# Masked cross-attention residual, then shared and routed mixture-of-experts feed-forward layers

A Trainium2 kernel in raw Bass, and a series of changes to it. Each change is traced through the code, then its result is given.

The kernel builds one `Queue` per engine and sorts its items by a time number, so each engine runs its items in that order and semaphores alone order engines against each other. For each of 16 head groups ("units"), PE projects Q and K, SP stores half-precision parts to `prt`, and `load_unit` brings them back into one of three `QK` buffers with mask rows added. `scores_max` finds row maxima, `place` writes their negatives as two more Q rows, and `attend` computes exponentials and the product with V. `finish_unit` reads the sums back, inverts them on DVE, spreads them through `recs` into `RB`, and adds the result to `X` on Pool. The later part normalises `X`, routes tokens, and runs the shared and the routed experts.

## The inputs

The reference program's inputs, by name, type and shape:

~~~text
x: float32 [8, 256, 512]
ctx_2048: float32 [8, 256, 512]
mask_Bx1x2048_fk1: float32 [8, 1, 512]
L0_xattn_Wq: float32 [256, 256]
L0_xattn_bq: float32 [256]
L0_xattn_Wk: float32 [256, 256]
L0_xattn_bk: float32 [256]
L0_xattn_Wv: float32 [256, 256]
L0_xattn_bv: float32 [256]
L0_ffn_router_w: float32 [8, 512]
L0_ffn_shared_gate: float32 [352, 512]
L0_ffn_shared_up: float32 [352, 512]
L0_ffn_shared_down: float32 [512, 352]
L0_ffn_w_gate: float32 [8, 352, 512]
L0_ffn_w_up: float32 [8, 352, 512]
L0_ffn_w_down: float32 [8, 512, 352]
~~~

## The kernel

This version passes the check below. Parts that the changes do not touch are left out, as marked.

~~~python
import concourse.bass as bass
from concourse import mybir
from contextlib import ExitStack
F32 = mybir.dt.float32
BF = mybir.dt.bfloat16
HF = mybir.dt.float16
U32 = mybir.dt.uint32
I32 = mybir.dt.int32
ALU = mybir.AluOpType
ACT = mybir.ActivationFunctionType
AX = mybir.AxisListType
B = 8
T = 512
NU = 16
NG = 32
NE = 8
NTILE = 39
NP = 20
NPRE = 3
NX = 53
QP = (0, 1, 0)
KP = (0, 0, 1)
NK = 55
IT = 1 / 8
IW = (128, 128, 96)
class Queue:
    def __init__(self):
        self.items = []
    def at(self, when, emit):
        self.items.append((when, len(self.items), emit))
    def run(self, eng):
        for _, _, emit in sorted(self.items, key=lambda x: x[:2]):
            emit(eng)
class Chain:
    def __init__(self, sem):
        self.sem, self.n = sem, 0
    def step(self, eng, ins):
        ins.then_inc(self.sem, 1)
        self.n += 1
        eng.wait_ge(self.sem, self.n)
def xattn_moe(nc, x, ctx, mask, maskc, wqkv, bqk, bv, sg, su, sd, we, out):
    prt = nc.dram_tensor("scr_parts", (NU, 2, 8, 48, T), HF, kind="Internal").ap()
    auxq = nc.dram_tensor("scr_auxq", (B, 5, T), HF, kind="Internal").ap()
    auxk = nc.dram_tensor("scr_auxk", (B, 7, T), HF, kind="Internal").ap()
    usc = nc.dram_tensor("scr_u", (NU, 2, 128, T), F32, kind="Internal").ap()
    recs = nc.dram_tensor("scr_recs", (NU, 128, 32), F32, kind="Internal").ap()
    xs = nc.dram_tensor("scr_xs", (256 * NP, T), BF, kind="Internal").ap()
    ys = nc.dram_tensor("scr_ys", (128 * NTILE, T), BF, kind="Internal").ap()
    stack = ExitStack()
    with stack:
        def sb(name, shape, dt):
            return stack.enter_context(nc.sbuf_tensor(name, shape, dt))
        def sem(name):
            return stack.enter_context(nc.semaphore(name))
        X = sb("X", [128, 16, T], F32)
        ident = sb("ident", [128, 128], F32)
        identb = sb("identb", [128, 128], BF)
        SW = sb("SW", [128, 4384], F32)
# ... lines 59 to 62 left out
        BIG = sb("BIG", [128, 8, 4352], BF)
        big = BIG[:, :, :].rearrange("p e n -> p (e n)")
        QK = big[:, 0:12288].bitcast(HF).rearrange("p (a b c d) -> p a b c d", a=3, b=2, c=4)
        identh = big[:, 12288:12416].bitcast(HF)
        SQ = big[:, 13312:15360].bitcast(F32).rearrange("p (a t) -> p a t", a=2)
        SQW = big[:, 15360:17408].bitcast(F32).rearrange("p (i k c) -> p i k c", i=2, k=2)
        OO = big[:, 17408:17664].bitcast(F32)
        late = big[:, 24576:34816].bitcast(F32)
        VT = late[:, 0:4096].rearrange("p (a b c d) -> p a b c d", a=2, b=4, c=16)
        FB = late[:, 4096:5120].rearrange("p (a t) -> p a t", a=2)
        E = sb("E", [128, 4, 4, T], F32)
        CT = sb("CT", [128, 2, 2, T], F32)
        XN = sb("XN", [128, 2, 2, T], F32)
        WP = sb("WP", [128, 3072], F32)
        WQ = WP[:, 0:1536].rearrange("p (a b c) -> p a b c", a=3, b=2)
        PT = WP[:, 1536:2560].bitcast(HF).rearrange("p (a b c) -> p a b c", a=2, b=2)
        ML = sb("ML", [128, 2, 4, T], F32)
        MB, U, A = ML[:, 0, 0:2, :], ML[:, 0, 2:4, :], ML[:, 1, 0:2, :]
# ... lines 81 to 84 left out
        TM = sb("TM", [128, B, 32], F32)
        zero = sb("zero", [128, 1], F32)
        few = big[:, 17664:17792].bitcast(F32)
        SQA = few[:, 0:4].rearrange("p (a k) -> p a k", a=2)
        NQK, BB, PW, IQ, KN = few[:, 4:8], few[:, 8:12], few[:, 12:16], few[:, 16:18], few[:, 18:20]
        COL = few[:, 20:36].rearrange("p (a k) -> p a k", a=2)
        mhalf = sb("mhalf", [128, 4], F32)
        MX = sb("MX", [128, 2, 16], F32)
        NMP = sb("NMP", [128, 2, 4, 8], HF)
        NT = sb("NT", [8, 2, T], HF)
        SM = sb("SM", [128, 32], F32)
        RC = sb("RC", [128, 32], F32)
        ST6 = sb("ST6", [128, 4, 6], F32)
        MV = sb("MV", [128, 4, 2], F32)
        VE = sb("VE", [128, 4], F32)
        R0 = sb("R0", [128, 4], F32)
        RT = sb("RT", [128, 4], F32)
        RR = sb("RR", [128, 2, 4], F32)
        NMR = sb("NMR", [128, 2, 4], F32)
# ... lines 104 to 107 left out
        SL = sb("SL", [128, 2, 16], U32)
        ET = sb("ET", [128, NTILE], I32)
        PS = stack.enter_context(nc.psum_tensor("PS", [128, 8, T], F32))
        AVB = 7
        ef = E[:, :, :, :].rearrange("p a b c -> p (a b c)")
        MK = ef[:, 1536:1568]
        Z = ef[:, 1568:1664].rearrange("p (k t) -> p k t", k=3)
        ZP = ef[:, 1664:1760].bitcast(HF).rearrange("p (r k t) -> p r k t", r=2, k=3)
        yT = [E[:, b, :, :] for b in range(4)]
        TH = WP[:, 2048:3072].rearrange("p (a n) -> p a n", a=2)
        Y = [CT[:, :, :, :].rearrange("p a b n -> p (a b) n"), XN[:, :, :, :].rearrange("p a b n -> p (a b) n")]
        YBF = [YB0[:, 0:4, :], YB0[:, 4:8, :]] + [ML[:, 0, 2 * i:2 * i + 2, :].rearrange("p a t -> p (a t)").bitcast(BF)
                                                  .rearrange("p (a t) -> p a t", a=4) for i in range(2)]
        HS = WP[:, 0:2048].rearrange("p (r a n) -> p r a n", r=2, a=2)
# ... lines 122 to 133 left out
        LG = table([T], rows=8)
        LT, LE = table([4, 8]), table([4, 8])
        LM, LS = table([4]), table([4])
        EQ = table([4, 8])
        OH = [table([16, 8]), table([16, 8])]
        MM, PF, TT, S0, S1, PO = (table([16, 8]) for _ in range(6))
        CM = late[:, at[0] - 512:at[0] - 512 + 8 * NTILE].rearrange("p (a b) -> p a b", b=8)
        NI = table([8], I32)
        TC, I0, I1, BX = (table([8]) for _ in range(4))
        SF = table([16])
        EF = table([NTILE])
# ... lines 145 to 148 left out
        XS = [cf[:, 1024 * i:1024 * i + 1024].rearrange("p (a n) -> p a n", a=2) for i in range(2)]
        XT = [cf[:, 2048 + 1024 * i:3072 + 1024 * i].rearrange("p (k n) -> p k n", k=4) for i in range(2)]
        YS = [xf[:, 1024 * i:1024 * i + 1024].rearrange("p (a n) -> p a n", a=2) for i in range(2)]
        HT = [xf[:, 2048 + 768 * i:2816 + 768 * i].rearrange("p (k n) -> p k n", k=3) for i in range(2)]
        HE = E[:, 2, 0, 0:384].bitcast(BF).rearrange("p (a n) -> p a n", a=2)
        GB = E[:, 0, 0:4, :].rearrange("p a t -> p (a t)").bitcast(BF).rearrange("p (a t) -> p a t", a=8)
        def qb(u):
            return (u % 3 - 1) % 3
        s = {n: sem(n) for n in (
            "we", "fill", "fz", "tr", "M", "rt", "sc", "yb", "xt", "xte", "g2", "th2", "h2", "d2", "de2", "ga", "hp", "ht", "hte",
            "w1", "w2", "tm", "fr0", "fr1", "pt0", "pt1",
            "w", "sw", "msk", "ax", "axw", "id", "vt1", "cst", "nm", "av",
            "rp", "rc", "mp", "mc", "oo", "sw2", "sqa", "bal0", "knd", "krd", "krr", "bal",
            "ave", "vs", "sr", "rr", "rw", "rb", "a", "lnA", "lnP", "lnB", "xn",
            "dch", "pch", "gu", "te", "th", "h", "lg", "dn", "de", "ba", "y", "le", "rx", "out")}
        s_x = [sem(f"x{i}") for i in range(B)]
        s_ct = [sem(f"ct{i}") for i in range(2)]
        s_mb = [sem(f"mb{i}") for i in range(2)]
        s_pw = [sem(f"pw{i}") for i in range(2)]
        s_ld = [sem(f"ld{i}") for i in range(3)]
        s_nl = [sem(f"nl{i}") for i in range(2)]
        s_u = [sem(f"u{i}") for i in range(2)]
        s_ua = [sem(f"ua{i}") for i in range(2)]
        s_ys = [sem(f"ys{i}") for i in range(2)]
        s_xs = [sem(f"xs{i}") for i in range(2)]
        s_g = [sem(f"gth{i}") for i in range(8)]
        pe, act, dve, pool, sp = (Queue() for _ in range(5))
        dch, pch = Chain(s["dch"]), Chain(s["pch"])
        ring, mring = [], []
        for g in range(NG):
            for st in range(4):
                for jj in range(2):
                    ring.append((g / 2 + (st + .5 * jj) * IT, ("x", g, st, jj)))
                    for a in range(2):
                        mring.append((g / 2 - 1 + (st + .1 + .5 * jj + .01 * a) * IT, ("s", g, st, jj, a)))
            ring.append((g / 2 - 1 + 5.75 * IT, ("n", g)))
# ... lines 185 to 196 left out
        NRING, NMX = len(ring), len(mring)
        def slot(name):
            return 3 + 2 * (zi[name] % 2)
        def take_slot(e, name):
            if zi[name] >= 2:
                e.wait_ge(s["rc"], zi[name] - 1)
        def take_bank(e, name):
            if yi[name] >= 3:
                e.wait_ge(s["mc"], yi[name] - 2)
        def load_x(b):
            return lambda e: e.dma_start(X[:, 2 * b:2 * b + 2, :], x[b].rearrange("(o p) t -> p o t", p=128))\
# ... lines 208 to 210 left out
        def load_mask(e, b):
            e.dma_start(MB[:, b % 2, :], mask[b:b + 1, :].broadcast_to([128, T])).then_inc(s_mb[b % 2], 16)
        def load_one(e):
            load_x(1)(e)
            load_source(e, 1)
            load_mask(e, 1)
        def sp_setup(e):
# ... lines 218 to 224 left out
            e.dma_start(WQ[:, 2, :, :], wqkv[:, 2]).then_inc(s["w2"], 16)
            e.dma_start(bvB[:, :], bv.broadcast_to([128, 256])).then_inc(s["cst"], 16)
            e.dma_start(smc[:, :], maskc).then_inc(s["cst"], 16)
            load_one(e)
        def fill_slots(i):
            def f(e):
                if i == 0:
                    e.wait_ge(s["fz"], 1)
                e.dma_start(xs[256 * i:256 * i + 256].rearrange("(a p) t -> p a t", p=128), YB0[:, 0:2, :])\
                    .then_inc(s["fill"], 16)
# ... lines 235 to 237 left out
        def load_tm(e):
            m8 = mask.rearrange("b (c t) -> b c t", t=32)
            for b in range(B):
                e.dma_start(TM[:, b, :], m8[b:b + 1].broadcast_to([8, 16, 32])).then_inc(s["tm"], 16)
        sp.at(0.3, load_tm)
        for b in range(2, B):
# ... lines 244 to 254 left out
        def pool_setup(e):
            e.memset(mhalf[:, :], -0.5)
            e.memset(PW[:, 0:2], -0.25)
            e.memset(PW[:, 2:4], 0.25)
            e.memset(OO, 1.0).then_inc(s["oo"], 1)
            e.memset(zero[:, :], 0.0)
            e.memset(identh, 0.0).then_inc(s["id"], 1)
# ... lines 262 to 275 left out
            e.wait_ge(s["id"], 8)
            e.tensor_scalar(rev8[:, :], iotaf[:, 0:8], -1.0, 8.0, ALU.mult, ALU.add).then_inc(s["id"], 1)
            e.memset(VT[:, :, :, :, 16:32], 1.0).then_inc(s["vt1"], 1)
            e.memset(YB0[:, 0:2, :], 0.0).then_inc(s["fz"], 1)
        pool.at(-20, pool_setup)
        def aux_store(e):
            e.wait_ge(s["ax"], 1)
            def q_row(r, p, k):
                e.dma_start(auxq[:, r, :].rearrange("b (c t) -> b c t", t=32), ZP[:, p, k, :]).then_inc(s["axw"], 16)
            def k_row(r, p):
                e.dma_start(auxk[:, r, :].rearrange("b (c t) -> b c t", t=32), ZP[:, p, 2, :]).then_inc(s["axw"], 16)
            q_row(0, 0, 0)
            q_row(1, 1, 0)
            q_row(2, 0, 1)
            q_row(3, 1, 1)
            q_row(4, 0, 1)
            k_row(2, 0)
            k_row(3, 0)
            k_row(4, 1)
            e.dma_start(auxk[:, 0:2, :].rearrange("b r t -> b (r t)"), ef[0:8, 0:512].bitcast(HF))\
                .then_inc(s["axw"], 16)
            e.dma_start(auxk[:, 5:7, :].rearrange("b r t -> b (r t)"), ef[0:8, 512:1024].bitcast(HF))\
                .then_inc(s["axw"], 16)
        pool.at(-12.5, aux_store)
        def dve_aux(e):
            e.memset(ef[0:8, 0:512].bitcast(HF), 32000.0)
            e.memset(ef[0:8, 512:1024].bitcast(HF), 32768.0)
            e.wait_ge(s["msk"], 16)
            e.tensor_scalar(Z[:, 0, :], MK[:, :], -1.0, 32000.0, ALU.add, ALU.mult)
            e.tensor_scalar(Z[:, 1, :], MK[:, :], 32000.0, None, ALU.mult)
            dch.step(e, e.tensor_scalar(Z[:, 2, :], MK[:, :], -1.0, 32000.0, ALU.add, ALU.mult))
            dch.step(e, e.tensor_copy(ZP[:, 0, :, :], Z[:, :, :]))
            e.tensor_tensor(ZP[:, 1, :, :], Z[:, :, :], ZP[:, 0, :, :], ALU.subtract).then_inc(s["ax"], 1)
        dve.at(-10.8, dve_aux)
        def norm(n, tA, tP, tB, tN):
            k = 2 if n < 8 else 4
            x0 = 2 * n if n < 8 else 4 * (n - 8)
            def stage_a(e):
# ... lines 314 to 323 left out
                dch.step(e, ins)
                e.tensor_scalar(VE[:, 0:k], MV[:, 0:k, 1], 1e-5, None, ALU.add).then_inc(s["lnA"], 1)
            def stage_p(e):
                e.wait_ge(s["lnA"], n + 1)
# ... lines 328 to 341 left out
            def normalise(e):
                e.wait_ge(s["lnB"], n + 1)
                if n < 8:
                    if n >= 2:
                        e.wait_ge(s["rp"], zi["q", 2 * n - 3, 1] + 1)
                    dst = XN[:, n % 2, :, :]
                else:
# ... lines 349 to 352 left out
                    elif n == 8:
                        e.wait_ge(s["mp"], yi["v", 15, 1] + 1)
                        e.wait_ge(s["rp"], zi["k", 15, 1] + 1)
                    else:
                        e.wait_ge(s["rp"], zi["q", 15, 1] + 1)
                    dst = Y[n % 2]
                for i in range(k):
# ... lines 360 to 366 left out
        DA = .2 * IT
        def weight_norms():
            name = ("w",)
            bank = yi[name] % 3
            def squares(e):
                e.wait_ge(s["w"], 32)
                e.activation(SQW[:, 0, :, :], WQ[:, 0, :, :], ACT.Square)
                e.wait_ge(s["w1"], 16)
                e.activation(SQW[:, 1, :, :], WQ[:, 1, :, :], ACT.Square).then_inc(s["sw2"], 1)
            act.at(-15, squares)
            def mm(e):
                e.wait_ge(s["sw2"], 1)
                e.wait_ge(s["oo"], 1)
                for i in range(2):
                    for o in range(2):
                        for kt in range(2):
                            ins = e.matmul(PS[:, bank, 2 * i + o:2 * i + o + 1], SQW[:, i, kt, 128 * o:128 * o + 128],
                                           OO[:, 0:1], start=(kt == 0), stop=(kt == 1))
                ins.then_inc(s["mp"], 1)
            pe.at(when_at[name], mm)
            def fetch(e):
                e.wait_ge(s["mp"], yi[name] + 1)
                dch.step(e, e.tensor_copy(NQK, PS[:, bank, 0:4]))
                e.tensor_tensor(BB, bqkc[:, :], bqkc[:, :], ALU.mult)
                e.tensor_scalar(NQK[:, 0:2], NQK[:, 0:2], 131072.0, None, ALU.mult).then_inc(s["mc"], 1)
            dve.at(when_at[name] + DA, fetch)
            def base_q(e):
                e.wait_ge(s["mc"], yi[name] + 1)
                pch.step(e, e.tensor_scalar(BB, BB, 512.0, None, ALU.mult))
                pch.step(e, e.tensor_tensor(IQ, NQK[:, 0:2], BB[:, 0:2], ALU.add))
                pch.step(e, e.tensor_scalar(IQ, IQ, 1e-30, None, ALU.max))
                pch.step(e, e.tensor_tensor(IQ, IQ, PW[:, 0:2], ALU.pow))
                pch.step(e, e.tensor_scalar(IQ, IQ, 8.0, None, ALU.mult))
            pool.at(when_at[name] + .3 * IT, base_q)
        def balance(b):
            name = ("f", b)
            bank = yi[name] % 3
            r8, bq, sk, bk = (COL[:, b % 2, 2 * i:2 * i + 2] for i in range(4))
            def squares(e):
                e.wait_ge(s_ct[b % 2], 16 * (b // 2 + 1))
                if b >= 2:
                    e.wait_ge(s["mp"], yi["f", b - 2] + 1)
                for kt in range(2):
                    ins = e.activation(SQ[:, kt, :], CT[:, b % 2, kt, :], ACT.Square,
                                       accum_out=SQA[:, b % 2, kt:kt + 1])
                ins.then_inc(s["sqa"], 1)
            act.at(-14 if b == 0 else when_at[name] - 1.2 * IT, squares)
            def mm(e):
                take_bank(e, name)
                e.wait_ge(s["sqa"], b + 1)
                for kt in range(2):
                    ins = e.matmul(PS[:, bank, 0:1], OO, SQA[:, b % 2, kt:kt + 1], start=(kt == 0), stop=(kt == 1))
                ins.then_inc(s["mp"], 1)
            pe.at(when_at[name], mm)
            def fetch(e):
                e.wait_ge(s["mp"], yi[name] + 1)
                if b:
                    e.wait_ge(s["krd"], b)
                e.tensor_tensor(KN, NQK[:, 2:4], PS[:, bank, 0:1].broadcast_to([128, 2]), ALU.mult)\
                    .then_inc(s["mc"], 1)
            dve.at(when_at[name] + DA, fetch)
            def ratio(e):
                e.wait_ge(s["mc"], yi[name] + 1)
                if b >= 2:
                    e.wait_ge(s["rc"], zi["k", 2 * b - 3, 1] + 1)
                pch.step(e, e.tensor_tensor(KN, KN, BB[:, 2:4], ALU.add))
                pch.step(e, e.tensor_scalar(KN, KN, 1e-30, None, ALU.max))
                pch.step(e, e.tensor_tensor(KN, KN, PW[:, 2:4], ALU.pow))
                e.tensor_tensor(r8, KN, IQ, ALU.mult).then_inc(s["krd"], 1)
            pool.at(when_at[name] + .31 * IT, ratio)
            def invert(e):
                e.wait_ge(s["krd"], b + 1)
                e.reciprocal(sk, r8).then_inc(s["krr"], 1)
            dve.at(when_at[name] + .6 * IT, invert)
            def columns(e):
                e.wait_ge(s["krr"], b + 1)
                e.tensor_tensor(bq, bqkc[:, 0:2], r8, ALU.mult)
                pch.step(e, e.tensor_scalar(sk, sk, 256.0, None, ALU.mult))
                e.tensor_tensor(bk, bqkc[:, 2:4], sk, ALU.mult).then_inc(s["bal"], 1)
            pool.at(when_at[name] + .32 * IT, columns)
        def project_qk(w, i):
            b, o = w // 2, w % 2
            def half(h):
                name = ("qk"[i], w, h)
                cols = slice(256 * h, 256 * h + 256)
                def mm(e):
                    take_slot(e, name)
                    if h == 0:
                        if i == 0:
                            e.wait_ge(s["xn"], b + 1)
                        else:
                            e.wait_ge(s_ct[b % 2], 16 * (b // 2 + 1))
                        if w == 0:
                            e.wait_ge(s["w1"], 16) if i else e.wait_ge(s["w"], 32)
                    for kt in range(2):
                        src = XN[:, b % 2, kt, cols] if i == 0 else CT[:, b % 2, kt, cols]
                        ins = e.matmul(PS[:, slot(name), 0:256], WQ[:, i, kt, 128 * o:128 * o + 128], src,
                                       start=(kt == 0), stop=(kt == 1))
                    ins.then_inc(s["rp"], 1)
                pe.at(when_at[name], mm)
                def evac(e):
                    e.wait_ge(s["rp"], zi[name] + 1)
                    e.wait_ge(s["bal"], b + 1)
                    if w and h == 0:
                        e.wait_ge(s["fr%d" % i], w)
                    e.activation(FB[:, i, cols], PS[:, slot(name), 0:256], ACT.Identity,
                                 bias=COL[:, b % 2, 4 * i + 2 + o:4 * i + 3 + o],
                                 scale=COL[:, b % 2, 4 * i + o:4 * i + o + 1]).then_inc(s["rc"], 1)
                act.at(when_at[name] + DA, evac)
            half(0)
            half(1)
        def split_part(w, i):
# ... lines 479 to 484 left out
            def split(e):
                e.wait_ge(s["rc"], zi[name] + 1)
                e.wait_ge(s_mb[b % 2], 16 * (b // 2 + 1))
                if w == 0:
# ... lines 489 to 498 left out
            def write(e):
                e.wait_ge(pt, w + 1)
                for m in range(3):
                    e.dma_start(prt[w, i, :, 16 * m:16 * m + 16, :], PT[:, i, (QP, KP)[i][m], :]).then_inc(s_pw[i], 16)
            sp.at(when_at[name] + 1.7 * IT, write)
        def load_unit(w):
            b = w // 2
            def emit(e):
                e.wait_ge(s_pw[0], 48 * (w + 1))
                e.wait_ge(s_pw[1], 48 * (w + 1))
                if w >= 3:
                    e.wait_ge(s["rp"], zi["x", 2 * w - 5, 3, 1] + 1)
                if w == 0:
                    e.wait_ge(s["axw"], 10 * 16)
                done = s_ld[w % 3]
                for i in range(2):
                    src = prt[w, i].rearrange("(j a) m t -> a m j t", a=2)
                    aux = (auxq, auxk)[i][b].rearrange("r (o t) -> r o t", o=1)
                    n = 7 if i else 5
                    for a in range(2):
                        e.dma_start(QK[64 * a:64 * a + 48, qb(w), i, :, :], src[a]).then_inc(done, 16)
                        e.dma_start(QK[64 * a + 48:64 * a + 48 + n, qb(w), i, :, :], aux.broadcast_to([n, 4, T]))\
                            .then_inc(done, 16)
            sp.at(w - 2 + 2.9 * IT, emit)
        def project_v(w):
            b, half = w // 2, w % 2
            def part(j):
                name = ("v", w, j)
                st = 2 * half + j
                bank = yi[name] % 3
                def mm(e):
                    take_bank(e, name)
                    if j == 0:
                        e.wait_ge(s_ct[b % 2], 16 * (b // 2 + 1))
                        if w == 0:
                            e.wait_ge(s["w2"], 16)
                    for kt in range(2):
                        ins = e.matmul(PS[:, bank, 0:256], CT[:, b % 2, kt, 128 * st:128 * st + 128],
                                       WQ[:, 2, kt, :], start=(kt == 0), stop=(kt == 1))
                    ins.then_inc(s["mp"], 1)
                pe.at(when_at[name], mm)
                def evac(e):
                    e.wait_ge(s["mp"], yi[name] + 1)
                    if w == 0 and j == 0:
                        e.wait_ge(s["cst"], 32)
                    if b >= 2:
                        e.wait_ge(s["av"], 16 * (b - 1))
                    e.tensor_tensor(VT[:, b % 2, st, :, 0:16], PS[:, bank, 0:256].rearrange("p (h d) -> p h d", d=16),
                                    bvB[:, :].rearrange("p (h d) -> p h d", d=16), ALU.add).then_inc(s["mc"], 1)
                dve.at(when_at[name] + DA, evac)
                def scale(e):
                    e.wait_ge(s["mc"], yi[name] + 1)
                    v = VT[:, b % 2, st, :, 0:16]
                    m = smc[:, 4 * b + st:4 * b + st + 1].rearrange("p (a c) -> p a c", a=1).broadcast_to([128, 16, 16])
# ... lines 553 to 556 left out
        def load_ctx(b):
            def emit(e):
                e.wait_ge(s["mp"], yi["v", 2 * b - 3, 1] + 1)
                e.wait_ge(s["rp"], zi["k", 2 * b - 3, 1] + 1)
                load_source(e, b)
                e.wait_ge(s["pt0"], 2 * b - 2)
                e.wait_ge(s["pt1"], 2 * b - 2)
                load_mask(e, b)
            sp.at(when_at["v", 2 * b - 3, 1] + .4 * IT, emit)
        def scores_max(g):
            u, j0 = g // 2, 2 * (g % 2)
            for tt in range(4):
                for jj in range(2):
                    for a in range(2):
                        name = ("s", g, tt, jj, a)
                        def mm(e, tt=tt, jj=jj, a=a, name=name):
                            take_bank(e, name)
                            if g % 2 == 0 and tt == jj == a == 0:
                                e.wait_ge(s_ld[u % 3], 8 * 16 * (u // 3 + 1))
                            rows = slice(64 * a, 64 * a + NX)
                            e.matmul(PS[:, yi[name] % 3, :], QK[rows, qb(u), 0, j0 + jj, 128 * tt:128 * tt + 128],
                                     QK[rows, qb(u), 1, j0 + jj, :], start=True, stop=True).then_inc(s["mp"], 1)
                        def mx(e, tt=tt, jj=jj, a=a, name=name):
                            e.wait_ge(s["mp"], yi[name] + 1)
                            c = 4 * tt + 2 * a + jj
                            e.tensor_reduce(MX[:, g % 2, c:c + 1], PS[:, yi[name] % 3, :], AX.X, ALU.max)\
                                .then_inc(s["mc"], 1)
                        pe.at(when_at[name], mm)
                        dve.at(when_at[name] + DA, mx)
            last = ("s", g, 3, 1, 1)
            def split(e):
                e.wait_ge(s["mc"], yi[last] + 1)
                if g >= 2:
                    e.wait_ge(s["rp"], zi["n", g - 2] + 1)
                top = MX[:, g % 2, :].rearrange("p (t a j) -> p t a j", t=4, a=2)
                p = NMP[:, g % 2, :, :].rearrange("p t (a q j) -> p t a q j", a=2, q=2)
# ... lines 593 to 598 left out
            def turn(e):
# ... lines 600 to 603 left out
                for tt in range(4):
                    ins = e.transpose(turned[:, 128 * tt:128 * tt + 128], NMP[:, g % 2, tt, :], identh)
                ins.then_inc(s["rp"], 1)
            pe.at(when_at[name], turn)
            def evac(e):
                e.wait_ge(s["rp"], zi[name] + 1)
                if g >= 2:
                    e.wait_ge(s_nl[g % 2], 32 * (g // 2))
                e.activation(NT[:, g % 2, :], turned[:, 0:T], ACT.Copy).then_inc(s["rc"], 1)
            act.at(when_at[name] + DA, evac)
            def place(e):
                e.wait_ge(s["rc"], zi[name] + 1)
                e.wait_ge(s_ld[u % 3], 8 * 16 * (u // 3 + 1))
                for a in range(2):
                    e.dma_start(QK[64 * a + NX:64 * a + NK, qb(u), 0, j0:j0 + 2, :], NT[4 * a:4 * a + 4, g % 2, :])\
                        .then_inc(s_nl[g % 2], 16)
            sp.at(when_at[name] + .3 * IT, place)
        def attend(g):
            u, j0, b = g // 2, 2 * (g % 2), g // 4
            t0 = g / 2
            for st in range(4):
                for jj in range(2):
                    name = ("x", g, st, jj)
                    def mm(e, st=st, jj=jj, name=name):
                        if st == 0 and jj == 0:
                            e.wait_ge(s_nl[g % 2], 32 * (g // 2 + 1))
                        take_slot(e, name)
                        for a in range(2):
                            rows = slice(64 * a, 64 * a + NK)
                            ins = e.matmul(PS[:, slot(name) + a, :],
                                           QK[rows, qb(u), 1, j0 + jj, 128 * st:128 * st + 128],
                                           QK[rows, qb(u), 0, j0 + jj, :], start=True, stop=True)
                        ins.then_inc(s["rp"], 1)
                    pe.at(when_at[name], mm)
                    def ex(e, st=st, jj=jj, name=name):
                        e.wait_ge(s["rp"], zi[name] + 1)
                        if 4 * g + st >= 4:
                            e.wait_ge(s["av"], 4 * g + st - 3)
                        elif st == 0 and jj == 0:
                            e.wait_ge(s["axw"], 10 * 16)
                            e.wait_ge(s["pt0"], 1)
                        e.activation(E[:, st, 2 * jj:2 * jj + 2, :], PS[:, slot(name):slot(name) + 2, :], ACT.Exp,
                                     scale=1 / 1024).then_inc(s["rc"], 1)
                    act.at(when_at[name] + DA, ex)
                def av(e, st=st):
                    e.wait_ge(s["rc"], zi["x", g, st, 1] + 1)
                    if st == 0:
                        if g:
# ... lines 652 to 672 left out
        def finish_unit(u):
            b, o = u // 2, u % 2
            t0 = u + 1 + 6 / 32
            def read(e):
                e.wait_ge(s_u[0], 16 * (u + 1))
                e.wait_ge(s_u[1], 16 * (u + 1))
                if u:
                    e.wait_ge(s["rr"], u)
                src = usc[u].rearrange("g (h d) t -> (g h) d t", d=32)
                e.dma_start(SM[:, :], src[:, 16, :].rearrange("h (c t) -> h c t", t=32)).then_inc(s["sr"], 16)
                if u == 0:
                    e.wait_ge(s["ax"], 1)
                if u >= 2:
                    e.wait_ge(s["a"], u - 1)
                e.dma_start(A[:, u % 2, :], src[:, 0:16, :]).then_inc(s_ua[u % 2], 16)
            sp.at(t0 + 5 / 32, read)
            def recip(e):
                e.wait_ge(s["sr"], 16 * (u + 1))
                if u:
                    e.wait_ge(s["rw"], 16 * u)
                if u == 0:
                    e.wait_ge(s["tm"], 16 * B)
                dch.step(e, e.reciprocal(RC[:, :], SM[:, :]))
                e.tensor_tensor(RC[:, :], RC[:, :], TM[:, b, :], ALU.mult).then_inc(s["rr"], 1)
            dve.at(t0 + 14.9 / 32, recip)
            def spread(e):
                e.wait_ge(s["rr"], u + 1)
                e.dma_start(recs[u], RC[:, :]).then_inc(s["rw"], 16)
            sp.at(t0 + 17.5 / 32, spread)
            def gather_back(e):
                e.wait_ge(s["rw"], 16 * (u + 1))
                if u:
                    e.wait_ge(s["a"], u)
                e.dma_start(RB[:, :], recs[u].rearrange("(h o c) t -> h o (c t)", o=1, c=16)
                            .broadcast_to([8, 16, T])).then_inc(s["rb"], 16)
            sp.at(t0 + (26 if u < 14 else 18) / 32, gather_back)
            def add(e):
                e.wait_ge(s["rb"], 16 * (u + 1))
                e.wait_ge(s_ua[u % 2], 16 * (u // 2 + 1))
                e.wait_ge(s["xn"], b + 1)
                pch.step(e, e.tensor_tensor(RB[:, :], A[:, u % 2, :], RB[:, :], ALU.mult))
                e.tensor_tensor(X[:, u, :], X[:, u, :], RB[:, :], ALU.add).then_inc(s["a"], 1)
            pool.at(t0 + (33 if u < 14 else 24) / 32, add)
        weight_norms()
        for b in range(B):
            balance(b)
        norm(0, -12, -13, -11, -11)
        norm(1, -1.5, -1.45, -1.4, -1.35)
        for b in range(2, B):
            norm(b, 2 * b - 5 + .70, 2 * b - 5 + .75, 2 * b - 4 + .31, 2 * b - 4 + .40)
        for w in range(NU):
            project_qk(w, 0)
            project_qk(w, 1)
            split_part(w, 0)
            split_part(w, 1)
# ... lines 728 to 756 left out
        def wait_pair(e, q):
            i = gi[q] - 2
            if i >= 0:
# ... lines 760 to 762 left out
                else:
                    e.wait_ge(s["h"], hq[p] + 1)
        def bc(ap, n=4):
            return ap.rearrange("p (a o) -> p a o", o=1).broadcast_to([128, n, 8])
        def turn_block(blk, j):
            item = ("T", blk, j)
            pair = 2 * (gi[item] % 2)
            def mm(e):
                if blk == 0 and j == 0:
                    e.wait_ge(s["mc"], NMX)
                    e.wait_ge(s["rc"], NRING)
                    e.wait_ge(s["ave"], NG)
                wait_pair(e, item)
                e.wait_ge(s["xn"], 8 + blk + 1)
                for k in (2 * j, 2 * j + 1):
                    for nt in range(4):
                        ins = e.transpose(PS[:, pair + k % 2, 128 * nt:128 * nt + 128],
                                          Y[blk % 2][:, nt, 128 * k:128 * k + 128], ident[:, :])
                ins.then_inc(s["gu"], 1)
# ... lines 782 to 788 left out
        def shared_gate_up(blk, it):
# ... lines 790 to 792 left out
            def mm(c, k):
                def f(e):
                    if c == 0 and k == 0:
                        wait_pair(e, item)
                        e.wait_ge(s["te"], 2 * (blk + 1))
                        if blk == 0:
                            e.wait_ge(s["sw"], 48)
                    wide = w + 8 if it == 2 and c == 0 else w
                    ins = e.matmul(PS[0:wide, pair + c, :], (sgw, suw)[c][:, k, 128 * it:128 * it + wide],
                                   yT[blk][:, k, :], start=(k == 0), stop=(k == 3))
                    if c == 1 and k == 3:
                        ins.then_inc(s["gu"], 1)
                return f
# ... lines 806 to 808 left out
            def tanh(e):
# ... lines 810 to 818 left out
                else:
                    e.wait_ge(s_pw[0], 48 * NU)
                    e.wait_ge(s_pw[1], 48 * NU)
                e.activation(TH[0:w, hq[item] % 2, :], PS[0:w, pair, :], ACT.Tanh, scale=0.5).then_inc(s["th"], 1)
            act.at(when(item) + .5 * dt_, tanh)
            def hidden(e):
                e.wait_ge(s["th"], hq[item] + 1)
                if it == 2:
                    e.wait_ge(s["lg"], blk + 1)
                    if blk == 0:
                        e.wait_ge(s["pt0"], NU)
                        e.wait_ge(s["pt1"], NU)
                    else:
                        e.wait_ge(s["a"], NU - 1 if blk == 1 else NU)
                    dst = HS2[0:w, H2[blk], :]
                else:
# ... lines 835 to 837 left out
                    else:
                        e.wait_ge(s["rp"], NRING)
                        e.wait_ge(s["mp"], NMX)
                        e.wait_ge(s_pw[0], 48 * NU)
                        dst = HS[0:w, blk, it, :]
                e.scalar_tensor_tensor(dst, TH[0:w, hq[item] % 2, :], 1.0, PS[0:w, pair + 1, :],
                                       ALU.add, ALU.mult).then_inc(s["h"], 1)
            dve.at(when(item) + .7 * dt_, hidden)
        def router(blk):
# ... lines 847 to 850 left out
            def mm(e):
                e.wait_ge(s["lg"], blk + 1)
                if r >= 4:
                    e.wait_ge(s["de"], r - 3)
                for nt in range(4):
                    ins = e.transpose(PS[:, bank, 8 * nt:8 * nt + 8], LG[:, 128 * nt:128 * nt + 128],
                                      ident[0:8, 0:8])
                ins.then_inc(s["dn"], 1)
# ... lines 859 to 893 left out
            def mm(e):
                e.wait_ge(s["M"], 1)
                e.wait_ge(s["tr"], 4)
                if r >= 4:
                    e.wait_ge(s["de"], r - 3)
                m = MM.rearrange("p a b -> p (a b)")
                e.matmul(PS[:, bank, 0:128], tri, m, start=True, stop=True)
                e.matmul(PS[:, bank, 128:256], ones, m, start=True, stop=True).then_inc(s["dn"], 1)
# ... lines 902 to 960 left out
            def mm(e):
                if nt == 0:
                    e.wait_ge(s["h"], hq["G", blk, 1] + 1)
                    e.wait_ge(s["h"], hq["G", blk, 0] + 1)
                if item == last[0]:
                    e.wait_ge(s["de2"], NTILE)
                    e.wait_ge(s["xte"], NP)
                    e.wait_ge(s["hte"], NTILE)
                if r >= 4:
                    e.wait_ge(s["de"], r - 3)
                n = slice(128 * nt, 128 * nt + 128)
                for it in range(3):
                    h = HS2[0:96, H2[blk], n] if it == 2 else \
                        HS[:, blk, it, n] if blk < 2 else E[:, 1, 2 * (blk - 2) + it, n]
                    ins = e.matmul(PS[:, bank, :], h, sdw[0:IW[it], it, :], start=(it == 0), stop=(it == 2))
                ins.then_inc(s["dn"], 1)
# ... lines 977 to 984 left out
            def f(e):
                e.wait_ge(s["xn"], 8 + blk + 1)
                for nt in range(4):
                    ins = e.tensor_tensor(X[:, 4 * blk + nt, :], X[:, 4 * blk + nt, :], Y[blk % 2][:, nt, :], ALU.add)
                ins.then_inc(s["ba"], 1)
# ... lines 990 to 1029 left out
            def f(e):
                if i <= 2:
                    e.wait_ge(s["rp"], zi["x", 31 if i else 29, 3, 1] + 1)
                if i == 3:
                    e.wait_ge(s["rc"], zi["k", 15, 1] + 1)
                if i >= 5:
                    e.wait_ge(s["av"], 4 * NG)
                load_expert(i)(e)
# ... lines 1038 to 1042 left out
            def f(e):
                if j == 0:
                    e.wait_ge(s["sc"], 16 * 32)
                    e.wait_ge(s["ba"], 3)
                    e.wait_ge(s["yb"], 3)
                    e.wait_ge(s["gu"], tuse[2] + 1)
                if j >= 2:
                    e.wait_ge(s["xt"], j - 1)
                e.dma_start(XS[j % 2], xs[256 * j:256 * j + 256].rearrange("(a p) t -> p a t", p=128))\
                    .then_inc(s_xs[j % 2], 16)
# ... lines 1053 to 1055 left out
            def mm(e):
                e.wait_ge(s_xs[j % 2], 16 * (j // 2 + 1))
                if j == 0:
                    e.wait_ge(s["de"], ndq)
                    e.wait_ge(s["id"], 6)
                else:
                    e.wait_ge(s["xte"], j)
                for k in range(4):
                    for a in range(2):
                        ins = e.transpose(bank[:, 256 * k + 128 * a:256 * k + 128 * a + 128],
                                          XS[j % 2][:, a, 128 * k:128 * k + 128], identb[:, :])
                ins.then_inc(s["xt"], 1)
# ... lines 1068 to 1076 left out
            def mm(e):
                if q == 0:
                    e.wait_ge(s["h"], len(hq))
                    e.wait_ge(s["we"], 16 * NE)
                    e.wait_ge(s["rt"], 1)
                if q >= 2:
                    e.wait_ge(s["h2"], q - 1)
                if a == 0:
                    e.wait_ge(s["xte"], j + 1)
                    if j % 4 == 0:
                        n = min(8, NTILE - q)
                        if not regs:
                            regs.extend(e.alloc_register(f"expert{i}") for i in range(8))
                        e.reg_load(regs[0:n], ET[0:1, q:q + n])
                expert[q] = e.snap(regs[q % 8], min_val=0, max_val=7 * 4352)
                for c in range(2):
                    for k in range(4):
                        ins = e.matmul(PS[:, 2 * a + c, 0:352], XT[j % 2][:, k, 128 * a:128 * a + 128],
                                       big[:, bass.ds(expert[q] + (1408 * c + 352 * k), 352)],
                                       start=(k == 0), stop=(k == 3))
                ins.then_inc(s["g2"], 1)
# ... lines 1098 to 1119 left out
            def mm(e):
                if q == 0:
                    e.wait_ge(s["hp"], 1)
                    e.wait_ge(s["de"], ndq)
                else:
                    e.wait_ge(s["hte"], q)
                e.wait_ge(s["h2"], q + 1)
                for k in range(3):
                    ins = e.transpose(bank[:, k, a, :], HE[:, a, 128 * k:128 * k + 128], identb[:, :])
                ins.then_inc(s["ht"], 1)
# ... lines 1130 to 1143 left out
            def mm(e):
                e.wait_ge(s["hte"], r + 1)
                if r >= 2:
                    e.wait_ge(s["de2"], r - 1)
                for it in range(3):
                    ins = e.matmul(PS[:, 4 + a, :], HT[j % 2][:, it, 128 * a:128 * a + 128],
                                   big[:, bass.ds(expert[r] + (2816 + 512 * it), 512)],
                                   start=(it == 0), stop=(it == 2))
                ins.then_inc(s["d2"], 1)
# ... lines 1153 to 1179 left out
            def f(e):
                if n == 0:
                    e.wait_ge(s_ys[0], 8 * NP)
                    e.wait_ge(s_ys[1], 8 * NP)
                    e.wait_ge(s["h"], len(hq))
                if n >= 8:
                    e.wait_ge(s["ga"], n - 7)
                e.indirect_dma_start(GB[:, n % 8, :], None, ys,
                                     bass.IndirectOffsetOnAxis(ap=SL[:, c, i:i + 1], axis=0)).then_inc(s_g[n % 8], 16)
            pool.at(te + n, f)
            def add(e):
                e.wait_ge(s_g[n % 8], 16 * (n // 8 + 1))
                if c == 0:
                    e.wait_ge(s["de"], dq["D", i // 4, i % 4] + 1)
                if c:
                    e.wait_ge(s["ga"], n)
                e.scalar_tensor_tensor(X[:, i, :], GB[:, n % 8, :], M8[:, i, c:c + 1], X[:, i, :],
                                       ALU.mult, ALU.add).then_inc(s["ga"], 1)
# ... lines 1198 to 1209 left out
        def _(eng):
            sp.run(eng)
# ... lines 1212 to 1223 left out
def kernel(**inputs):
# ... lines 1225 to 1231 left out
    def rows(w):
        return c(w.T.reshape(-1, 128, w.shape[0]).transpose(1, 0, 2))
# ... lines 1234 to 1253 left out
    args = {n: nc.dram_tensor(f"in_{n}", v.shape, mybir.dt.from_np(v.dtype), kind="ExternalInput").ap()
            for n, v in arrays.items()}
    out = nc.dram_tensor("out_0", (8, 256, 512), F32, kind="ExternalOutput").ap()
# ... lines 1257 to 1260 left out
~~~

## The check

Each version is built for the chip and then run in the instruction-level simulator with its race detector on. The run must end, and the outputs must be finite and agree with the reference within bounds. A version can fail by a data race (a PSUM bank conflict among them), a semaphore race, a deadlock, NaN or inf, wrong values, a read of memory that it has not written, or a refusal by the build. The simulator fills memory that was never written with NaN and refuses most reads of bytes that still belong to an earlier tile.

## Change 1, to the kernel above

~~~diff
--- before.py
+++ after.py
@@ -572,7 +572,7 @@
                         def mm(e, tt=tt, jj=jj, a=a, name=name):
                             take_bank(e, name)
                             if g % 2 == 0 and tt == jj == a == 0:
-                                e.wait_ge(s_ld[u % 3], 8 * 16 * (u // 3 + 1))
+                                e.wait_ge(s_ld[u % 3], 4 * 16 * (u // 3 + 1))
                             rows = slice(64 * a, 64 * a + NX)
                             e.matmul(PS[:, yi[name] % 3, :], QK[rows, qb(u), 0, j0 + jj, 128 * tt:128 * tt + 128],
                                      QK[rows, qb(u), 1, j0 + jj, :], start=True, stop=True).then_inc(s["mp"], 1)
~~~

The first score matmul of each unit in `scores_max` now waits for `s_ld[u % 3]` to reach `4 * 16 * (u // 3 + 1)` instead of `8 * 16 * (u // 3 + 1)`. Two things are to be checked: whether the new count is reached only after every `load_unit` DMA of that unit has landed in `QK`, and whether later matmuls on the same `QK` rows are ordered after those DMAs.

`load_unit` loops over two values of `i` and two of `a` and starts two DMAs in each pass, so a unit has eight, each adding 16 to `s_ld[w % 3]`. Unit 0 raises that semaphore to 128, and the four DMAs with `i == 0` are issued before the four with `i == 1`. The new threshold for unit 0 is 64. The Trainium skill's page "DMA: Bandwidth & Descriptors" says that completion is not FIFO and that a count partly filled by several DMAs does not tell which bytes have landed. Any mixture of the eight can make 64, and even the first four alone leave `QK[rows, qb(u), 1, j0 + jj, :]` unloaded, which this matmul reads. For unit 3 the threshold is 128, which unit 0 alone already supplied.

The other score matmuls of the unit call only `take_bank`, so PE order behind this one wait is all they have. `place` still asks for the full count, which orders `attend` through `s_nl`, but not the scores. The first score matmul of unit 0 passes a wait whose producers are undetermined.

Verdict: it fails with a semaphore race.

Result: the version failed with a semaphore race.

~~~text
SemaphoreRace: PE (I-977) waits for semaphore $187 ld0 >= 64, which can be met by SP (I-77) (incremented it to 16), SP (I-78) (incremented it to 32), SP (I-79) (incremented it to 48), SP (I-80) (incremented it to 64) and also by SP (I-79) (incremented it to 48), SP (I-80) (incremented it to 64), SP (I-81) (incremented it to 80), SP (I-82) (incremented it to 96): on hardware the wait may pass after either.
~~~

## Change 2, to the kernel above

This one passes the check and is taken as given; a later change starts from it.

~~~diff
--- before.py
+++ after.py
@@ -158,7 +158,7 @@
             "we", "fill", "fz", "tr", "M", "rt", "sc", "yb", "xt", "xte", "g2", "th2", "h2", "d2", "de2", "ga", "hp", "ht", "hte",
             "w1", "w2", "tm", "fr0", "fr1", "pt0", "pt1",
             "w", "sw", "msk", "ax", "axw", "id", "vt1", "cst", "nm", "av",
-            "rp", "rc", "mp", "mc", "oo", "sw2", "sqa", "bal0", "knd", "krd", "krr", "bal",
+            "rp", "rc", "mp", "mc", "oo", "sw2", "sqa", "bal0", "knd", "krd", "krr", "bal", "axp0",
             "ave", "vs", "sr", "rr", "rw", "rb", "a", "lnA", "lnP", "lnB", "xn",
             "dch", "pch", "gu", "te", "th", "h", "lg", "dn", "de", "ba", "y", "le", "rx", "out")}
         s_x = [sem(f"x{i}") for i in range(B)]
@@ -613,7 +613,7 @@
             act.at(when_at[name] + DA, evac)
             def place(e):
                 e.wait_ge(s["rc"], zi[name] + 1)
-                e.wait_ge(s_ld[u % 3], 8 * 16 * (u // 3 + 1))
+                e.wait_ge(s_ld[u % 3], 4 * 16 * (u // 3 + 1))
                 for a in range(2):
                     e.dma_start(QK[64 * a + NX:64 * a + NK, qb(u), 0, j0:j0 + 2, :], NT[4 * a:4 * a + 4, g % 2, :])\
                         .then_inc(s_nl[g % 2], 16)
@@ -698,21 +698,19 @@
             def spread(e):
                 e.wait_ge(s["rr"], u + 1)
                 e.dma_start(recs[u], RC[:, :]).then_inc(s["rw"], 16)
-            sp.at(t0 + 17.5 / 32, spread)
-            def gather_back(e):
                 e.wait_ge(s["rw"], 16 * (u + 1))
                 if u:
                     e.wait_ge(s["a"], u)
                 e.dma_start(RB[:, :], recs[u].rearrange("(h o c) t -> h o (c t)", o=1, c=16)
                             .broadcast_to([8, 16, T])).then_inc(s["rb"], 16)
-            sp.at(t0 + (26 if u < 14 else 18) / 32, gather_back)
+            sp.at(t0 + 17.5 / 32, spread)
             def add(e):
                 e.wait_ge(s["rb"], 16 * (u + 1))
                 e.wait_ge(s_ua[u % 2], 16 * (u // 2 + 1))
                 e.wait_ge(s["xn"], b + 1)
                 pch.step(e, e.tensor_tensor(RB[:, :], A[:, u % 2, :], RB[:, :], ALU.mult))
                 e.tensor_tensor(X[:, u, :], X[:, u, :], RB[:, :], ALU.add).then_inc(s["a"], 1)
-            pool.at(t0 + (33 if u < 14 else 24) / 32, add)
+            pool.at(t0 + 24 / 32, add)
         weight_norms()
         for b in range(B):
             balance(b)
~~~

## Change 3, on top of change 2

~~~diff
--- before.py
+++ after.py
@@ -39,7 +39,7 @@
         self.n += 1
         eng.wait_ge(self.sem, self.n)
 def xattn_moe(nc, x, ctx, mask, maskc, wqkv, bqk, bv, sg, su, sd, we, out):
-    prt = nc.dram_tensor("scr_parts", (NU, 2, 8, 48, T), HF, kind="Internal").ap()
+    prt = nc.dram_tensor("scr_parts", (NU, 2, 8, NK, T), HF, kind="Internal").ap()
     auxq = nc.dram_tensor("scr_auxq", (B, 5, T), HF, kind="Internal").ap()
     auxk = nc.dram_tensor("scr_auxk", (B, 7, T), HF, kind="Internal").ap()
     usc = nc.dram_tensor("scr_u", (NU, 2, 128, T), F32, kind="Internal").ap()
@@ -169,6 +169,7 @@
         s_nl = [sem(f"nl{i}") for i in range(2)]
         s_u = [sem(f"u{i}") for i in range(2)]
         s_ua = [sem(f"ua{i}") for i in range(2)]
+        s_ap = [sem(f"axp{i}") for i in "eo"]
         s_ys = [sem(f"ys{i}") for i in range(2)]
         s_xs = [sem(f"xs{i}") for i in range(2)]
         s_g = [sem(f"gth{i}") for i in range(8)]
@@ -297,6 +298,19 @@
             e.dma_start(auxk[:, 5:7, :].rearrange("b r t -> b (r t)"), ef[0:8, 512:1024].bitcast(HF))\
                 .then_inc(s["axw"], 16)
         pool.at(-12.5, aux_store)
+        def aux_place(b):
+            def f(e):
+                if b < 2:
+                    e.wait_ge(s["axw"], 10 * 16)
+                for i in range(2):
+                    n = 7 if i else 5
+                    src = (auxq, auxk)[i][b].rearrange("(o r) t -> o r t", o=1).broadcast_to([8, n, T])
+                    for o in range(2):
+                        e.dma_start(prt[2 * b + o, i, :, 48:48 + n, :], src).then_inc(s_ap[b % 2] if b else s["axp0"], 16)
+            return f
+        pool.at(-12.4, aux_place(0))
+        for b in range(1, B):
+            sp.at(-1 + .1 if b == 1 else 2 * b - 4 + .1, aux_place(b))
         def dve_aux(e):
             e.memset(ef[0:8, 0:512].bitcast(HF), 32000.0)
             e.memset(ef[0:8, 512:1024].bitcast(HF), 32768.0)
@@ -508,17 +522,12 @@
                 e.wait_ge(s_pw[1], 48 * (w + 1))
                 if w >= 3:
                     e.wait_ge(s["rp"], zi["x", 2 * w - 5, 3, 1] + 1)
-                if w == 0:
-                    e.wait_ge(s["axw"], 10 * 16)
-                done = s_ld[w % 3]
+                e.wait_ge(s_ap[b % 2], 64 * ((b + 1) // 2)) if b else e.wait_ge(s["axp0"], 64)
                 for i in range(2):
-                    src = prt[w, i].rearrange("(j a) m t -> a m j t", a=2)
-                    aux = (auxq, auxk)[i][b].rearrange("r (o t) -> r o t", o=1)
-                    n = 7 if i else 5
+                    src = prt[w, i].rearrange("(j a) r t -> a r j t", a=2)
+                    n = NK if i else NX
                     for a in range(2):
-                        e.dma_start(QK[64 * a:64 * a + 48, qb(w), i, :, :], src[a]).then_inc(done, 16)
-                        e.dma_start(QK[64 * a + 48:64 * a + 48 + n, qb(w), i, :, :], aux.broadcast_to([n, 4, T]))\
-                            .then_inc(done, 16)
+                        e.dma_start(QK[64 * a:64 * a + n, qb(w), i, :, :], src[a, 0:n]).then_inc(s_ld[w % 3], 16)
             sp.at(w - 2 + 2.9 * IT, emit)
         def project_v(w):
             b, half = w // 2, w % 2
@@ -572,7 +581,7 @@
                         def mm(e, tt=tt, jj=jj, a=a, name=name):
                             take_bank(e, name)
                             if g % 2 == 0 and tt == jj == a == 0:
-                                e.wait_ge(s_ld[u % 3], 8 * 16 * (u // 3 + 1))
+                                e.wait_ge(s_ld[u % 3], 4 * 16 * (u // 3 + 1))
                             rows = slice(64 * a, 64 * a + NX)
                             e.matmul(PS[:, yi[name] % 3, :], QK[rows, qb(u), 0, j0 + jj, 128 * tt:128 * tt + 128],
                                      QK[rows, qb(u), 1, j0 + jj, :], start=True, stop=True).then_inc(s["mp"], 1)
~~~

The auxiliary rows are now copied into a widened `prt` by `aux_place`, and `load_unit` fills `QK` with four DMAs per unit instead of eight. Two things are to be checked: whether the `s_ap` and `axp0` counts guarantee that both units' auxiliary rows are in `prt` before `load_unit` reads them, and whether the `s_ld` thresholds in `scores_max` and `place` equal the increments of four DMAs.

`aux_place(b)` starts four DMAs, two values of `i` by two of `o`, so it adds 64. Batch 0 has `axp0` to itself, with a wait for 64. On `s_ap[1]`, batches 1, 3, 5, 7 bring 64, 128, 192, 256, and on `s_ap[0]` batches 2, 4, 6 bring 64, 128, 192; `64 * ((b + 1) // 2)` gives exactly these. On SP, `aux_place(b + 2)` at 2b + .1 follows both loads of batch b, the later at 2b - 1 + 2.9/8, so no later increment can fill the count. `aux_place(0)` and `aux_place(1)` wait for `axw` at 160, the ten stores of `aux_store`; later batches sit behind `aux_place(1)` on SP.

The stores fill `prt` rows 48 to 52 for Q and 48 to 54 for K, apart from rows 0 to 47 that `write` fills. `load_unit` reads `NX` = 53 and `NK` = 55 rows, hence only written ones. Its four DMAs add 64 per unit, and units sharing `s_ld[u % 3]` are three apart, so `4 * 16 * (u // 3 + 1)` is the full count in both `scores_max` and `place`.

Verdict: it passes the check.

Result: the version passed the check.

## Change 4, on top of change 3

~~~diff
--- before.py
+++ after.py
@@ -707,6 +707,8 @@
             def spread(e):
                 e.wait_ge(s["rr"], u + 1)
                 e.dma_start(recs[u], RC[:, :]).then_inc(s["rw"], 16)
+            sp.at(t0 + 17.5 / 32, spread)
+            def gather_back(e):
                 e.wait_ge(s["rw"], 16 * (u + 1))
                 if u:
                     e.wait_ge(s["a"], u)
~~~

Inside `spread`, a line `sp.at(t0 + 17.5 / 32, spread)` and a `def gather_back(e):` are inserted, so the load of `RB` becomes the body of `gather_back`. Two things are to be checked: whether each unit queues `spread` once, so that the `s["rw"]` counts and writes to `recs` match their waits, and whether `gather_back` is queued so that `s["rb"]` rises for `add`.

The inserted `sp.at(t0 + 17.5 / 32, spread)` stands at the indentation of `def spread`, so it ends that function. The version it starts from already has the same line after the `RB` load, and it stays. Each unit therefore queues `spread` twice at one time, and `Queue.run` emits both. For unit 0 the first copy waits for `rr >= 1` and starts `recs[0]` from `RC`; the second waits for the same `rr >= 1`, already met, and starts the same write. No `rw` wait stands between them. The Trainium skill's page "DMA: Bandwidth & Descriptors" says that two DMAs on one queue are not ordered without a wait on the completion semaphore, so two writes of `recs[0]` race. Both carry the same `RC` bytes, so on a chip this overlap alone would not spoil `recs[0]`.

`rw` now gains 32 per unit, while `recip` waits for `16 * u`. `gather_back` is defined and never given to `sp.at`, so `rb` stays 0 and `add` could never pass `16 * (u + 1)`. That stall would come later: SP issues the second write directly after the first.

Verdict: it fails with a data race.

Result: the version failed with a data race.

~~~text
RaceCondition: Single-core race (core 0)
WRITE(scr_recs) without proper synchronization with prior op WRITE(scr_recs) that updates rw to 16, but this WRITE only waited on rw >= 0. Both are SDMA packets (numbered per (queue, engine) ring, over the whole run, in the order their producers registered them): prior is packets on HWDGE queue of SP (qSPDynamicHW) engines 0,1,2,3,4,5,6,7,8,9,10,11,12,13,14,15 (#88 on engine 0); current is packets on HWDGE queue of SP (qSPDynamicHW) engines 0,1,2,3,4,5,6,7,8,9,10,11,12,13,14,15 (#89 on engine 0): same ring (engine 0), but no packet from #88 up to (not including) #89 carries DMB or WB, and a bi [cut]
[cut]
~~~
